# A change to a kernel

A Trainium2 kernel in raw Bass. Each change is traced through the code before it is run; then its result is given, and at the end why.

## The inputs

From the reference program:

~~~python
kernel_name = 'mk_macaron_d1_jaxref_r4_6227c6'
_drawn_inputs = setup_inputs
def setup_inputs(seed: int=0):
    np.random.seed(seed)
    _w = jnp.asarray
    def _L0_attn_setup():
        import jax, jax.numpy as jnp
        import numpy as np
        LAMBDA_0 = 1.0
        EPS = 1e-06
        key = jax.random.key(seed)
        ks = jax.random.split(key, 5)
        B, T, D, H = (4, 512, 256, 128)
        x = jax.random.normal(ks[0], (B, T, D), dtype=jnp.float32)
        Wq = jax.random.normal(ks[1], (H, D), dtype=jnp.float32) * D ** (-0.5)
        Wk = jax.random.normal(ks[2], (H, D), dtype=jnp.float32) * D ** (-0.5)
        Wv = jax.random.normal(ks[3], (H, D), dtype=jnp.float32) * D ** (-0.5)
        Wo = jax.random.normal(ks[4], (D, H), dtype=jnp.float32) * H ** (-0.5)
        bq = jnp.zeros((H,), jnp.float32)
        bk = jnp.zeros((H,), jnp.float32)
        bv = jnp.zeros((H,), jnp.float32)
        bo = jnp.zeros((D,), jnp.float32)
        return {'x': x, 'Wq': Wq, 'bq': bq, 'Wk': Wk, 'bk': bk, 'Wv': Wv, 'bv': bv, 'Wo': Wo, 'bo': bo}
    _L0_attn_in = _L0_attn_setup()
    def _L0_ffn_setup():
        import jax, jax.numpy as jnp
        import numpy as np
        EMB = 256
        FF = 4 * EMB
        def _ternary(w):
            scale = jnp.maximum(jnp.mean(jnp.abs(w)), 1e-08)
            w_t = jnp.clip(jnp.round(w / scale), -1.0, 1.0)
            return w + jax.lax.stop_gradient(w_t - w)
        key = jax.random.key(seed)
        kx, k1, k2, kb1, kb2 = jax.random.split(key, 5)
        x = jax.random.normal(kx, (4, 512, EMB), dtype=jnp.float32)
        lim1 = 1.0 / np.sqrt(EMB)
        lim2 = 1.0 / np.sqrt(FF)
        W1 = jax.random.uniform(k1, (FF, EMB), jnp.float32, -lim1, lim1)
        b1 = jax.random.uniform(kb1, (FF,), jnp.float32, -lim1, lim1)
        W2 = jax.random.uniform(k2, (EMB, FF), jnp.float32, -lim2, lim2)
        b2 = jax.random.uniform(kb2, (EMB,), jnp.float32, -lim2, lim2)
        return {'x': x, 'W1': W1, 'b1': b1, 'W2': W2, 'b2': b2}
    _L0_ffn_in = _L0_ffn_setup()
    _d = {'L0_attn_x': _L0_attn_in['x'], 'L0_attn_Wq': _L0_attn_in['Wq'], 'L0_attn_bq': _L0_attn_in['bq'], 'L0_attn_Wk': _L0_attn_in['Wk'], 'L0_attn_bk': _L0_attn_in['bk'], 'L0_attn_Wv': _L0_attn_in['Wv'], 'L0_attn_bv': _L0_attn_in['bv'], 'L0_attn_Wo': _L0_attn_in['Wo'], 'L0_attn_bo': _L0_attn_in['bo'], 'L0_ffn_W1': _L0_ffn_in['W1'], 'L0_ffn_b1': _L0_ffn_in['b1'], 'L0_ffn_W2': _L0_ffn_in['W2'], 'L0_ffn_b2': _L0_ffn_in['b2']}
    _x0 = _d['L0_attn_x']
    _d['L0_attn_x'] = jax.random.normal(jax.random.fold_in(jax.random.key(seed), 1), (8, 1024, 256), dtype=_x0.dtype)
    del _x0
    return _d
def setup_inputs(seed=0):
    import zlib
    import numpy as np
    out = dict(_drawn_inputs(seed))
    spreads = {'L0_attn_bq': (0.0, 0.1),
     'L0_attn_bk': (0.0, 0.1),
     'L0_attn_bv': (0.0, 0.1),
     'L0_attn_bo': (0.0, 2.0)}
    factors = {'L0_ffn_b1': 8.0, 'L0_ffn_b2': 200.0}
    for name, (base, spread) in spreads.items():
        noise = np.random.default_rng([zlib.crc32(name.encode()), seed]).standard_normal(out[name].shape)
        drawn = base * np.exp(spread * noise) if base else spread * noise
        out[name] = jnp.asarray(drawn.astype(out[name].dtype))
    for name, factor in factors.items():
        out[name] = (out[name] * factor).astype(out[name].dtype)
    return out
~~~

## The kernel

This version passes the check below. Parts that the changes do not touch are left out, as marked.

~~~python
# ... lines 1 to 4 stand in the diff
F16 = mybir.dt.float16
ALU = mybir.AluOpType
ACT = mybir.ActivationFunctionType
AX_X = mybir.AxisListType.X
P = 128
BATCH, T, D = 8, 1024, 256
H = 128
FF = 1024
DC = D // P
FC = FF // P
TOKENS = BATCH * T
BLOCK = 512
BT = BLOCK // P
NBLOCK = TOKENS // BLOCK
CHUNKS = T // P
NP = BATCH * CHUNKS
GROUP = 4
NG = NP // GROUP
HC = CHUNKS // 2
NSTEP = 2 * BATCH
LN_EPS = 1e-5
NORM_EPS = 1e-6
W = 32
RW = W // 2
NW = P // W
# ... lines 30 to 35 stand in the diff
    def later(self, k):
        p = self.s + k
        return Step(self.pair + p // 2, p % 2)
def steps(eng, count, body, head=3, tail=1):
    for n in range(head):
        body(Step(n // 2, n % 2))
    with eng.Fori(head // 2, (count - tail) // 2) as m:
        body(Step(m, 1))
        body(Step(m + 1, 0))
    for n in range(count - tail, count):
        body(Step(n // 2, n % 2))
def is_first(st):
    return isinstance(st.n, int) and st.n == 0
def is_last(st, count):
    return isinstance(st.n, int) and st.n == count - 1
def constants(nc, ctx, c):
    def sb(name, shape, dt=F32):
        return ctx.enter_context(nc.sbuf_tensor(name, shape, dt))
    c.w1 = sb("w1_ternary", [P, DC, FF], F16)
    c.w2 = sb("w2_ternary", [P, FC, D], F16)
    c.b1 = sb("b1_columns", [P, FC])
    c.hb2 = sb("half_b2_rows", [P, D])
    c.ident = sb("ident", [P, P])
    c.ident16 = sb("ident16", [P, P], F16)
    c.causal = sb("causal", [P, P])
    c.minus_half = sb("minus_half", [P, BT])
    c.eps = sb("ln_eps", [P, BT])
    c.plus_half = sb("plus_half", [P, BT])
    c.R = [sb(f"lane_rows{i}", [P, W, 2 * W]) for i in range(2)]
    c.lane_ident = sb("lane_ident", [P, RW, W])
class Preparation:
    def __init__(self, nc, ctx, a, c, ps):
        def tmp(name, shape, dt=F32):
            return ctx.enter_context(nc.sbuf_tensor(name, shape, dt))
        def sem(name):
            return ctx.enter_context(nc.semaphore(name))
        self.nc, self.a, self.c = nc, a, c
        self.raw = [tmp("w1_raw", [P, DC * FF]), tmp("w2_raw", [P, FC * D])]
        self.tern = [c.w1[:].rearrange("p c f -> p (c f)"), c.w2[:].rearrange("p c d -> p (c d)")]
        self.absw = tmp("abs_w", [P, 2, 2048])
        self.part = tmp("partial_sums", [P, 2, 32])
# ... lines 77 to 93 left out
    def load(self, sp, i):
        view = self.a["W2T" if i else "W1T"].rearrange("(c p) f -> p c f", p=P)
        sp.dma_start(self.raw[i][:].rearrange("p (c f) -> p c f", c=FC if i else DC), view
# ... lines 97 to 108 left out
    def link(self, v, ins):
        self.links += 1
        ins.then_inc(self.dve, 1)
        v.wait_ge(self.dve, self.links)
    def sums(self, v, i):
        nc = self.nc
        for h in range(2):
            v.wait_ge(self.abs_done, 2 * i + h + 1)
            ins = nc.vector.tensor_reduce(
                self.part[:, i, 16 * h:16 * h + 16],
                self.absw[:, i, 1024 * h:1024 * h + 1024].rearrange("p (a b) -> p a b", b=64), AX_X, ALU.add)
        self.link(v, ins)
        nc.vector.tensor_reduce(self.colsum[:, i:i + 1], self.part[:, i], AX_X, ALU.add).then_inc(self.sums_done, 1)
# ... lines 122 to 133 left out
                                                  ALU.is_lt))
    def ternary(self, v, i):
        nc, thr = self.nc, self.thr
        nc.vector.scalar_tensor_tensor(out=self.tern[i], in0=self.raw[i][:], scalar=thr[:, 0, i:i + 1],
                                       in1=self.below[:, i], op0=ALU.is_gt, op1=ALU.subtract
                                       ).then_inc(self.ready[i], 1)
    def constants(self, pool):
        nc, c = self.nc, self.c
        nc.gpsimd.memset(c.minus_half[:], -0.5)
        nc.gpsimd.memset(c.eps[:], LN_EPS)
        nc.gpsimd.memset(c.plus_half[:], 0.5)
        nc.gpsimd.memset(self.mean_w[:], 1.0 / (FF * D))
        nc.gpsimd.memset(c.ident[:], 0.0)
        nc.gpsimd.memset(c.causal[:], 1.0).then_inc(self.pool, 1)
        pool.wait_ge(self.pool, 1)
        nc.gpsimd.affine_select(out=c.ident[:], in_=c.ident[:], compare_op=ALU.not_equal, fill=1.0,
                                base=0, pattern=[[1, P]], channel_multiplier=-1)
        nc.gpsimd.affine_select(out=c.causal[:], in_=c.causal[:], compare_op=ALU.is_ge, fill=0.0,
                                base=0, pattern=[[1, P]], channel_multiplier=-1).then_inc(self.pool, 1)
        pool.wait_ge(self.pool, 2)
        nc.gpsimd.tensor_copy(c.ident16[:], c.ident[:]).then_inc(self.consts_done, 1)
        pool.wait_ge(self.consts_done, 1)
    def leaf_constants(self, pool):
        nc, c = self.nc, self.c
        nc.gpsimd.memset(c.lane_ident[:], 0.0)
        for i in range(2):
            nc.gpsimd.memset(c.R[i][:], 0.0).then_inc(self.pool, 1)
        pool.wait_ge(self.pool, 4)
        for h in range(2):
            half = c.lane_ident[h * NP:(h + 1) * NP]
            nc.gpsimd.affine_select(out=half, in_=half, compare_op=ALU.not_equal, fill=1.0, base=h,
                                    pattern=[[2, RW], [-1, W]], channel_multiplier=0).then_inc(self.pool, 1)
        pool.wait_ge(self.pool, 6)
def feed_forward(nc, name, src, dst, c, a=None):
    x_v = src.rearrange("(n p t) d -> n p t d", p=P, t=BT)
    o_v = dst.rearrange("(n p t) d -> n p t d", p=P, t=BT)
    with ExitStack() as ctx:
        def sb(what, shape, dt=F32):
# ... lines 172 to 179 stand in the diff
        mv = sb("mean_var", [P, BT, 2])
        ve = sb("var_eps", [P, BT])
        rstd = sb("rstd", [P, BT])
# ... lines 183 to 195 stand in the diff
        bn_done = sem("bn_done")
        stats_done = sem("stats_done")
        ve_done = sem("ve_done")
        rstd_done = sem("rstd_done")
        xn_done = sem("xn_done")
# ... lines 201 to 208 stand in the diff
        y_done = sem("y_done")
# ... lines 210 to 215 stand in the diff
            steps(eng, NBLOCK, step, tail=3)
        with nc.Block() as block:
            @block.sync
            def _(sp):
                def load(st):
                    if not (isinstance(st.n, int) and st.n < 2):
# ... lines 222 to 228 stand in the diff
                if prep:
                    prep.load(sp, 0)
# ... lines 231 to 236 stand in the diff
                def stats(st):
                    v.wait_ge(x_in[st.s], 16 * (st.pair + 1))
                    for t in range(BT):
                        i = nc.vector.bn_stats(bn[:, t], x[st.s][:, t])
                    i.then_inc(bn_done, 1)
                    v.wait_ge(bn_done, st.n + 1)
                    wait(v, rstd_done, st.n)
                    nc.vector.memset(gate[:], 0.0)
                    for t in range(BT):
                        i = nc.vector.bn_aggr(mv[:, t], bn[:, t])
                    i.then_inc(stats_done, 1)
                def normalise(st):
                    v.wait_ge(rstd_done, st.n + 1)
                    wait(v, xh_done, st.n)
                    wait(v, xl_done, st.n)
                    for t in range(BT):
                        i = nc.vector.tensor_scalar(xn[:, t], x[st.s][:, t], mv[:, t, 0:1], rstd[:, t:t + 1],
                                                    ALU.subtract, ALU.mult)
                    i.then_inc(xn_done, 1)
                def rest(st, f):
                    v.wait_ge(g_done, FC * st.n + f + 1)
                    if f == 0:
# ... lines 259 to 269 stand in the diff
                        v.wait_ge(xb_done, st.n + 1)
                        wait(v, stored[st.s], st.pair * 16)
                    nc.vector.scalar_tensor_tensor(out=xo[st.s][:, t], in0=ps_y[t % 2][:], scalar=0.5,
                                                   in1=xb[st.s][:, t], op0=ALU.mult, op1=ALU.add
                                                   ).then_inc(xo_done, 1)
                def step(st):
                    first, last, prev = is_first(st), is_last(st, NBLOCK), st.later(-1)
                    if not last:
                        normalise(st.later(1))
                    for f in range(FC):
                        rest(st, f)
                        if not first and f in (2, 4, 6):
                            finish(prev, (f - 2) // 2)
                        if first and prep:
                            if f == 1:
                                prep.threshold(v, 1)
                            elif f == 4:
# ... lines 287 to 294 stand in the diff
                        finish(prev, BT - 1)
                stats(Step(0, 0))
                if prep:
                    prep.sums(v, 0)
                normalise(Step(0, 0))
                if prep:
                    prep.threshold(v, 0)
# ... lines 302 to 308 stand in the diff
                    finish(Step((NBLOCK - 1) // 2, (NBLOCK - 1) % 2), t)
            @block.gpsimd
            def _(pool):
                def rsqrt(st):
                    pool.wait_ge(stats_done, st.n + 1)
                    nc.gpsimd.tensor_tensor(ve[:], mv[:, :, 1], c.eps[:], ALU.add).then_inc(ve_done, 1)
                    pool.wait_ge(ve_done, st.n + 1)
                    wait(pool, xn_done, st.n)
# ... lines 317 to 323 stand in the diff
                    wait(pool, xo_done, BT * (st.n - 1)) if not is_first(st) else None
                    nc.gpsimd.tensor_tensor(xb[st.s][:], x[st.s][:],
                                            c.hb2[:].unsqueeze(1).to_broadcast([P, BT, D]),
                                            ALU.add).then_inc(xb_done, 1)
                def step(st):
                    if not is_last(st, NBLOCK):
                        split(st.later(1))
                    add_bias(st)
                    if two_ahead(st):
                        rsqrt(st.later(2))
                if prep:
                    prep.constants(pool)
                rsqrt(Step(0, 0))
                split(Step(0, 0))
                if prep:
                    pool.wait_ge(xl_done, 1)
                    prep.leaf_constants(pool)
                    pool.wait_ge(prep.hb2_done, 1)
                rsqrt(Step(0, 1))
                run(pool, step)
            @block.scalar
# ... lines 345 to 351 stand in the diff
                    if f == 0:
                        wait(act, y_done, BT * (st.n - 1)) if not is_first(st) else None
                    nc.scalar.activation(hh[st.s][:, f], ps_h[f % 4][:], ACT.Gelu, bias=c.b1[:, f:f + 1])
                    nc.scalar.activation(ps_h[f % 4][:], ps_h[f % 4][:], ACT.Gelu,
                                         bias=c.b1[:, f:f + 1]).then_inc(g_done, 1)
                def store(st):
                    wait(act, xo_done, BT * (st.n + 1))
                    act.dma_start(o_v[st.n], xo[st.s][:]).then_inc(stored[st.s], 16)
                def step(st):
                    late = st.later(-2)
                    for f in range(FC):
                        gelu(st, f)
                        if f == 2 and not (isinstance(st.n, int) and st.n < 2):
                            store(late)
                        if f == 0 and not is_last(st, NBLOCK):
                            high(st.later(1))
                if prep:
                    prep.absolute(act)
                high(Step(0, 0))
                run(act, step)
                store(Step(NBLOCK // 2 - 1, 0))
                store(Step(NBLOCK // 2 - 1, 1))
                for s in range(2):
# ... lines 375 to 399 stand in the diff
                def second_product(st, t, half):
                    if t == 0 and half == 0:
                        pe.wait_ge(hl_done, FC * (st.n + 1))
                        if prep and is_first(st):
                            pe.wait_ge(prep.ready[1], 1)
                    if half == 0 and not (is_first(st) and t < 2):
                        pe.wait_ge(xo_done, BT * st.n + t - 1)
                    for f in range(half * FC // 2, (half + 1) * FC // 2):
                        for part in (hh, hl):
                            ins = nc.tensor.matmul(ps_y[t % 2][:], part[st.s][:, f, t * P:(t + 1) * P], c.w2[:, f],
                                                   start=(f == 0 and part is hh), stop=(f == FC - 1 and part is hl))
                    if half:
                        ins.then_inc(y_done, 1)
                def step(st):
                    first, last, prev = is_first(st), is_last(st, NBLOCK), st.later(-1)
                    for f in range(FC):
# ... lines 416 to 428 stand in the diff
                run(pe, step)
                for t in range(BT):
                    for half in range(2):
                        second_product(Step((NBLOCK - 1) // 2, (NBLOCK - 1) % 2), t, half)
def keys(nc, x1, m, c, a):
    x_v = x1.rearrange("(n c t) d -> n t c d", c=HC, t=P)
    uT_v = m.uT.rearrange("(c b) i j -> b i c j", b=BATCH)
    with ExitStack() as ctx:
        def sb(what, shape, dt=F32):
            return ctx.enter_context(nc.sbuf_tensor(f"keys_{what}", shape, dt))
        def psum(what, shape, dt=F32):
            return ctx.enter_context(nc.psum_tensor(f"keys_{what}", shape, dt))
        def sem(what):
            return ctx.enter_context(nc.semaphore(f"keys_{what}"))
        w = sb("wk", [P, DC, H])
        bias = sb("bk", [P, H])
        x = [sb(f"x{s}", [P, HC, D]) for s in range(2)]
        bn = sb("bn", [P, HC, 6])
        gate, no_sum = sb("gate", [P, 1]), sb("no_sum", [P, 1])
        mv = sb("mean_var", [P, HC, 2])
        ve = sb("var_eps", [P, HC])
        rstd = sb("rstd", [P, HC])
        xn = sb("xn", [P, HC, D])
        aT = [sb(f"aT{s}", [P, HC, DC, P]) for s in range(2)]
        k = [sb(f"k{s}", [P, HC, H]) for s in range(2)]
        junk = sb("junk", [P, HC, H])
        ksq = sb("k_squared", [P, HC])
        norm = sb("k_norm", [P, HC])
        norm_eps = sb("k_norm_eps", [P, HC])
        rnorm = sb("k_norm_inverse", [P, HC])
        u = [sb(f"u{s}", [P, HC, H]) for s in range(2)]
        uT = [sb(f"uT{s}", [P, HC, P]) for s in range(2)]
        ps_a = psum("ps_a", [P, HC, DC, P])
        ps_k = [psum(f"ps_k{s}", [P, HC, H]) for s in range(2)]
        ps_u = psum("ps_u", [P, HC, P])
        ps_p = [psum(f"ps_p{s}", [P, HC, P]) for s in range(2)]
        w_in = sem("w_in")
# ... lines 466 to 487 left out
        def stage(st, lag, what):
            at = st.later(lag)
            if not isinstance(at.n, int) or 0 <= at.n < NSTEP:
                what(at)
        def run(eng, step, tail=4):
            steps(eng, NSTEP + 3, step, head=5, tail=tail)
        with nc.Block() as block:
            @block.sync
            def _(sp):
# ... lines 497 to 503 left out
                def store_u(st):
                    sp.wait_ge(uT_done, st.n + 1)
                    sp.dma_start(uT_v[st.pair, :, HC * st.s:HC * st.s + HC], uT[st.s][:]
                                 ).then_inc(uT_stored[st.s], 16)
                def step(st):
                    stage(st, 2, load)
                    stage(st, -1, store_a)
                    stage(st, -3, store_u)
# ... lines 512 to 515 left out
                run(sp, step, tail=6)
# ... lines 517 to 520 left out
            def _(v):
                def stats(st):
                    v.wait_ge(x_in[st.s], 16 * (st.pair + 1))
# ... lines 524 to 540 left out
                def add_bias(st):
                    v.wait_ge(product_done, st.n + 1)
                    if not is_first(st):
# ... lines 544 to 557 left out
                def prefix(st, j):
                    if j == 0:
                        v.wait_ge(p_done, st.n + 1)
                        if is_first(st):
# ... lines 562 to 567 left out
                    nc.vector.tensor_tensor(m.KK[:, bass.ds(st.pair + (chunk + 1) * BATCH, 1), :],
                                            ps_p[st.s][:, j:j + 1], m.KK[:, bass.ds(st.pair + chunk * BATCH, 1), :],
                                            ALU.add).then_inc(kk_done, 1)
                def step(st):
                    def sums(j):
                        stage(st, -3, lambda x: prefix(x, j))
                    stage(st, 0, normalise)
                    stage(st, 1, stats)
                    stage(st, -2, add_eps)
                    sums(0)
                    stage(st, 1, aggregate)
                    stage(st, -2, invert)
                    sums(1)
                    sums(2)
                    stage(st, -1, add_bias)
                    sums(3)
# ... lines 584 to 589 left out
                run(v, step)
            @block.gpsimd
            def _(pool):
# ... lines 593 to 602 left out
                def step(st):
                    stage(st, 1, rsqrt)
                    stage(st, -1, root)
                rsqrt(Step(0, 0))
                run(pool, step)
            @block.scalar
            def _(act):
                def copy_aT(st):
                    act.wait_ge(ta_done, st.n + 1)
                    if not is_first(st):
                        wait(act, product_done, st.n - 1)
                    wait(act, aT_stored[st.s], 16 * st.pair)
# ... lines 615 to 623 left out
                def scale_u(st):
                    act.wait_ge(rnorm_done, st.n + 1)
                    if not is_first(st):
# ... lines 627 to 630 left out
                def copy_uT(st):
                    act.wait_ge(tu_done, st.n + 1)
                    wait(act, uT_stored[st.s], 16 * st.pair)
                    nc.scalar.activation(uT[st.s][:], ps_u[:], ACT.Copy).then_inc(uT_done, 1)
                def step(st):
                    stage(st, -3, copy_uT)
                    stage(st, 0, copy_aT)
                    stage(st, -2, scale_u)
                    stage(st, -1, squares)
                run(act, step)
            @block.tensor
            def _(pe):
                def turn_a(st):
                    pe.wait_ge(xn_done, st.n + 1)
                    wait(pe, aT_done, 2 * st.n)
                    for j in range(HC):
                        for d in range(DC):
                            i = nc.tensor.transpose(ps_a[:, j, d], xn[:, j, d * P:(d + 1) * P], c.ident[:])
                    i.then_inc(ta_done, 1)
                def product(st):
                    pe.wait_ge(aT_done, 2 * (st.n + 1))
                    if not is_first(st):
                        wait(pe, k_done, st.n - 1)
                    for j in range(HC):
                        for d in range(DC):
                            i = nc.tensor.matmul(ps_k[st.s][:, j], aT[st.s][:, j, d], w[:, d],
                                                 start=(d == 0), stop=(d == DC - 1))
# ... lines 658 to 663 left out
                def squares(st):
                    pe.wait_ge(u_done, st.n + 1)
                    if not is_first(st):
# ... lines 667 to 670 left out
                def step(st):
                    stage(st, -3, squares)
                    stage(st, -3, turn_u)
                    stage(st, 0, turn_a)
                    stage(st, -1, product)
                pe.wait_ge(w_in, 32)
                run(pe, step)
LEAF_IN, LEAF_OUT, TURN_N, SCHUR, FIRST, ROWS, COLUMNS, QV, DOTS = (
    "leaf in", "leaf out", "turn n", "schur", "first", "rows", "columns", "qv", "dots")
# ... lines 680 to 692 left out
BANKS = 4
# ... lines 694 to 705 left out
class Fills:
    def __init__(self, plan):
        self.start, self.users = [], []
        for kind, _, w in plan:
            self.start.append(len(self.users))
# ... lines 711 to 717 left out
def factorise(nc, name, end, m, c, a=None):
# ... lines 719 to 721 left out
    with ExitStack() as ctx:
        def sb(what, shape, dt=F32):
            return ctx.enter_context(nc.sbuf_tensor(f"{name}_{what}", shape, dt))
        def psum(what, shape, dt=F32):
            return ctx.enter_context(nc.psum_tensor(f"{name}_{what}", shape, dt))
        def sem(what):
            return ctx.enter_context(nc.semaphore(f"{name}_{what}"))
# ... lines 729 to 733 left out
        if first_time:
            wqv = sb("wqv", [P, DC, 2, H])
# ... lines 736 to 738 left out
            aT = [sb(f"aT{s}", [P, HC, DC, P]) for s in range(2)]
# ... lines 740 to 746 left out
        ps_lane = psum("ps_lane", [P, 2, 512])
        M = ps_lane[:].rearrange("p a (b x) -> p (a b) x", x=2 * W)
        ps = [psum(f"ps{i}", [P, 512]) for i in range(BANKS)]
        ps_q = psum("ps_q", [P, HC, P])
        ps_v = psum("ps_v", [P, HC, H])
# ... lines 752 to 778 left out
        def yds_before(index):
            return sum(groups_of(w)[1] for kind, _, w in plan[:index] if kind == SCHUR)
        with nc.Block() as block:
            @block.sync
            def _(sp):
# ... lines 784 to 812 left out
            def _(pool):
# ... lines 814 to 833 left out
                if first_time:
                    nc.gpsimd.memset(ones[:], 1.0).then_inc(ones_done, 1)
                    pool.wait_ge(w_in, 64)
                    for index, (kind, o, w) in enumerate(plan):
# ... lines 838 to 843 left out
            def _(v):
                links = [0]
                def note(ins):
                    links[0] += 1
                    ins.then_inc(chain, 1)
# ... lines 849 to 933 left out
                for index, (kind, o, w) in enumerate(plan):
# ... lines 935 to 941 left out
            def _(act):
# ... lines 943 to 986 left out
                for index, (kind, o, w) in enumerate(plan):
# ... lines 988 to 1008 left out
            def _(pe):
                def free(fill):
                    last = fill - BANKS
                    if last >= 0:
                        user = fills.users[last]
                        pe.wait_ge(act_emptied if user == "act" else dve_emptied,
                                   fills.emptied(last + 1, user))
# ... lines 1016 to 1029 left out
                def turn(fill, source, final=None):
                    to = free(fill)
                    for k in range(8):
                        if final:
                            pe.wait_ge(row_done, final(k))
                        i = nc.tensor.transpose(to[0:W, k * NP:(k + 1) * NP], source(k), c.ident[0:NP, 0:NP])
                    i.then_inc(filled, 1)
                def leaf_out(first, o):
                    r = leaf_number(o)
                    for q in range(4):
                        turn(first + q, lambda k: c.R[r % 2][0:NP, 8 * q + k, W:],
# ... lines 1041 to 1044 left out
                def turn_n(first, o):
                    for q in range(4):
                        turn(first + q, lambda k: c.R[leaf_number(o) % 2][0:NP, :, W + 8 * q + k])
# ... lines 1048 to 1071 left out
                def qv(n):
# ... lines 1073 to 1076 left out
                    for d in range(DC):
                        i = nc.tensor.matmul(ps_q[:], wqv[:, d, 0], aT[s][:, :, d], start=(d == 0), stop=(d == DC - 1))
# ... lines 1079 to 1081 left out
                    for j in range(HC):
                        for d in range(DC):
                            i = nc.tensor.matmul(ps_v[:, j], aT[s][:, j, d], wqv[:, d, 1],
                                                 start=(d == 0), stop=(d == DC - 1))
# ... lines 1086 to 1106 left out
                for index, (kind, o, w) in enumerate(plan):
# ... lines 1108 to 1130 left out
def gram(nc, m, c):
    uT_v, UA_v = (y.rearrange("(g k) i j -> g i k j", k=GROUP) for y in (m.uT, m.UA))
    with ExitStack() as ctx:
        def sb(what, shape, dt=F32):
            return ctx.enter_context(nc.sbuf_tensor(f"gram_{what}", shape, dt))
        def psum(what):
            return [ctx.enter_context(nc.psum_tensor(f"gram_{what}{i}", [P, GROUP, P], F32)) for i in range(2)]
        def sem(what):
            return ctx.enter_context(nc.semaphore(f"gram_{what}"))
# ... lines 1140 to 1142 left out
        ps_a, ps_w, ps_g, ps_u = (psum(x) for x in ("ps_a", "ps_w", "ps_g", "ps_u"))
# ... lines 1144 to 1149 left out
        with nc.Block() as block:
            @block.sync
            def _(sp):
# ... lines 1153 to 1160 left out
                def step(st):
                    if not is_last(st, NG):
                        load_a(st.later(1))
                        load_b(st.later(1))
# ... lines 1165 to 1168 left out
            def _(v):
                def scale(st):
                    if not is_first(st):
# ... lines 1172 to 1175 left out
                def copy_w(st):
                    v.wait_ge(w_done, st.n + 1)
                    if not is_first(st):
# ... lines 1179 to 1186 left out
                def step(st):
                    if not isinstance(st.n, int) or st.n + 2 < NG:
                        scale(st.later(2))
                    copy_w(st)
                    if not is_first(st):
                        add_identity(st.later(-1))
# ... lines 1193 to 1197 left out
            def _(act):
                def copy_a(st):
                    act.wait_ge(a_done, st.n + 1)
                    if not is_first(st):
                        wait(act, w_done, st.n - 1)
                    nc.scalar.activation(A[st.s][:], ps_a[st.s][:], ACT.Copy).then_inc(A_done, 1)
                def copy_ua(st):
                    act.wait_ge(u_done, st.n + 1)
                    wait(act, stored[st.s], 16 * st.pair)
# ... lines 1207 to 1210 left out
                def step(st):
                    if not is_last(st, NG):
                        copy_a(st.later(1))
                    if not is_first(st):
                        copy_ua(st.later(-1))
                        store(st.later(-1))
# ... lines 1217 to 1223 left out
            def _(pe):
                def inverse(st):
                    pe.wait_ge(td_done, st.n + 1)
                    if not is_first(st):
# ... lines 1228 to 1232 left out
                def times_u(st):
                    pe.wait_ge(ua_in[st.s], 16 * (st.pair + 1))
                    pe.wait_ge(A_done, st.n + 1)
                    if not is_first(st):
# ... lines 1237 to 1240 left out
                def products(st):
                    pe.wait_ge(ub_in[st.s], 16 * (st.pair + 1))
                    pe.wait_ge(W_done, st.n + 1)
                    if not is_first(st):
# ... lines 1245 to 1252 left out
                def step(st):
                    if not is_last(st, NG):
                        inverse(st.later(1))
                    times_u(st)
                    if not is_first(st):
                        products(st.later(-1))
# ... lines 1259 to 1261 left out
def outputs(nc, x1, x2, m, c, a):
    x_v, o_v = (y.rearrange("(b c t) d -> c t b d", b=BATCH, t=P) for y in (x1, x2))
    UA_v, qT_v, v_v = (y.rearrange("(g k) i j -> g i k j", k=GROUP) for y in (m.UA, m.qT, m.v))
    with ExitStack() as ctx:
        def sb(what, shape, dt=F32):
            return ctx.enter_context(nc.sbuf_tensor(f"out_{what}", shape, dt))
        def psum(what, shape):
            return ctx.enter_context(nc.psum_tensor(f"out_{what}", shape, F32))
        def sem(what):
            return ctx.enter_context(nc.semaphore(f"out_{what}"))
# ... lines 1272 to 1280 left out
        ps_z, ps_s, ps_n, ps_o, ps_m = (psum(y, group) for y in ("ps_z", "ps_s", "ps_n", "ps_o", "ps_m"))
        ps_r = psum("ps_r", wide)
# ... lines 1283 to 1291 left out
        with nc.Block() as block:
            @block.sync
            def _(sp):
# ... lines 1295 to 1300 left out
                def load_rest(st):
                    load(st, qT, qT_v[st.n], q_in, o_done)
                    load(st, v0, v_v[st.n], v_in, vd_done)
                    load(st, x, x_v[st.pair, :, GROUP * st.s:GROUP * st.s + GROUP], x_in, xb_done)
                def step(st):
                    if not is_last(st, NG):
                        load_rest(st.later(1))
                    if not isinstance(st.n, int) or st.n + 2 < NG:
                        load_ua(st.later(2))
# ... lines 1310 to 1316 left out
            def _(pool):
                def scale_v(st):
                    pool.wait_ge(v_in[st.s], 16 * (st.pair + 1))
                    pool.wait_ge(dcol_done, st.n + 1)
                    if not is_first(st):
# ... lines 1322 to 1324 left out
                def add_bias(st):
                    pool.wait_ge(x_in[st.s], 16 * (st.pair + 1))
                    if not is_first(st):
# ... lines 1328 to 1330 left out
                def step(st):
                    if not is_last(st, NG):
                        scale_v(st.later(1))
                    add_bias(st)
# ... lines 1335 to 1338 left out
            def _(v):
                def pick_d(st):
                    if not is_first(st):
# ... lines 1342 to 1344 left out
                def mask(st):
                    v.wait_ge(s_done, st.n + 1)
                    if not is_first(st):
# ... lines 1348 to 1353 left out
                def residual(st):
                    v.wait_ge(r_done, st.n + 1)
                    v.wait_ge(xb_done, st.n + 1)
                    wait(v, stored[st.s], 16 * st.pair)
                    nc.vector.tensor_tensor(xo[st.s][:], ps_r[:], xb[st.s][:], ALU.add).then_inc(xo_done, 1)
                def step(st):
                    if not is_last(st, NG):
                        pick_d(st.later(1))
                    mask(st)
                    if not is_first(st):
                        residual(st.later(-1))
                    update(st)
# ... lines 1366 to 1379 left out
            def _(act):
                def copy(st, dst, src, made, used, done):
                    act.wait_ge(made, st.n + 1)
                    if not is_first(st):
                        wait(act, used, st.n - 1)
                    nc.scalar.activation(dst[st.s][:], src[:], ACT.Copy).then_inc(done, 1)
                def store(st):
                    act.wait_ge(xo_done, st.n + 1)
                    act.dma_start(o_v[st.pair, :, GROUP * st.s:GROUP * st.s + GROUP], xo[st.s][:]
                                  ).then_inc(stored[st.s], 16)
                def step(st):
                    if not is_last(st, NG):
                        copy(st.later(1), zT, ps_z, z_done, n_done, zT_done)
                    copy(st, zn, ps_n, n_done, m_done, zn_done)
                    if not is_first(st):
                        store(st.later(-1))
                    copy(st, oT, ps_o, o_done, r_done, oT_done)
# ... lines 1397 to 1402 left out
            def _(pe):
                def z_product(st):
                    pe.wait_ge(UA_in[st.s], 16 * (st.pair + 1))
# ... lines 1406 to 1410 left out
                def scores(st):
                    pe.wait_ge(zT_done, st.n + 1)
                    pe.wait_ge(q_in[st.s], 16 * (st.pair + 1))
# ... lines 1414 to 1421 left out
                def attend(st):
# ... lines 1423 to 1425 left out
                    if is_first(st):
# ... lines 1427 to 1438 left out
                def project_out(st):
                    if is_first(st):
# ... lines 1441 to 1446 left out
                def step(st):
                    if not is_last(st, NG):
                        z_product(st.later(1))
                    scores(st)
                    if not is_first(st):
                        project_out(st.later(-1))
                    attend(st)
# ... lines 1454 to 1458 left out
def macaron(nc, a, out):
# ... lines 1460 to 1464 left out
    m.aT = dram("aT_scratch", (NSTEP, P, HC, DC, P))
    with ExitStack() as ctx:
        c = Names()
        constants(nc, ctx, c)
        feed_forward(nc, "ffn1", a["x"], x1, c, a)
        with ExitStack() as own:
            m.KK, m.Tn, m.Tt = (own.enter_context(nc.sbuf_tensor(n, [P, NP, P], F32)) for n in ("KK", "Tn", "Tt"))
            m.dinv, m.ndinv = (own.enter_context(nc.sbuf_tensor(n, [P, NP], F32)) for n in ("dinv", "minus_dinv"))
            m.knorm, m.uq = (own.enter_context(nc.sbuf_tensor(n, [P, NP], F32)) for n in ("k_norms", "u_dot_q"))
# ... lines 1474 to 1479 left out
def kernel(**inputs):
    import numpy as np
    import concourse.bacc as bacc
    from concourse import mybir as _mybir
    from concourse.bass_utils import run_bass_kernel_spmd
    g = {k.replace("L0_", ""): np.asarray(v) for k, v in inputs.items()}
    laid = {
# ... lines 1487 to 1489 left out
        "b1": g["ffn_b1"].reshape(FC, P).T,
# ... lines 1491 to 1505 left out
~~~

## The check

Each version is built for the chip and then run in the instruction-level simulator with its race detector on. The run must end, and the outputs must be finite and agree with the reference within bounds. A version can fail by a data race, a semaphore race, a deadlock, NaN or inf, wrong values, a read of memory that it has not written, or a refusal by the build. The simulator fills memory that was never written with NaN and refuses most reads of bytes that still belong to an earlier tile. The race detector takes semaphore waits and drains, with what follows from them, as order. Queue order serves between TensorE's matmuls and transposes, except in the row-tile case below; on another engine it does not order a compute instruction's write after an earlier compute instruction's read, whatever the distance. It also counts as data races, when nothing orders them, two engines on one PSUM bank and 32-partition quadrant, reads included; two matmuls from different row tiles of one tiling mode into one bank and quadrant; and two Pool instructions in which different Q7 cores both read or both write the same 16 partitions, the cores being counted from each operand's start partition. A wait on an engine's compute instruction covers its earlier compute instructions. Most reads of SBUF or PSUM bytes last written under another tensor's name are refused, padding included.

## Change 1, to the kernel above

~~~diff
--- before.py
+++ after.py
@@ -1,4 +1,4 @@
-from contextlib import ExitStack
+from contextlib import ExitStack, contextmanager
 import concourse.bass as bass
 from concourse import mybir
 F32 = mybir.dt.float32
@@ -30,6 +30,14 @@
 def wait(eng, sem, value):
     if not isinstance(value, int) or value > 0:
         eng.wait_ge(sem, value)
+@contextmanager
+def semaphores(nc, prefix):
+    taken = []
+    def sem(what):
+        taken.append(nc.alloc_semaphore(name=prefix + what))
+        return taken[-1]
+    yield sem
+    nc.clear_and_free_semaphores(taken)
 class Step:
     def __init__(self, pair, parity):
         self.pair, self.s, self.n = pair, parity, pair * 2 + parity
@@ -172,8 +180,7 @@
             return ctx.enter_context(nc.sbuf_tensor(f"{name}_{what}", shape, dt))
         def psum(what, shape, dt=F32):
             return ctx.enter_context(nc.psum_tensor(f"{name}_{what}", shape, dt))
-        def sem(what):
-            return ctx.enter_context(nc.semaphore(f"{name}_{what}"))
+        sem = ctx.enter_context(semaphores(nc, f"{name}_"))
         x = [sb(f"x{s}", [P, BT, D]) for s in range(2)]
         bn = sb("bn", [P, BT, 6])
         gate = sb("gate", [P, 1])
@@ -183,13 +190,12 @@
         xn = sb("xn", [P, BT, D])
         xh = sb("xn_high", [P, BT, D], F16)
         xl = sb("xn_rest", [P, BT, D], F16)
-        xTh = [sb(f"xT_high{s}", [P, DC, BLOCK], F16) for s in range(2)]
-        xTl = [sb(f"xT_rest{s}", [P, DC, BLOCK], F16) for s in range(2)]
+        xTh = [sb(f"xT_high{s}", [P, BT, DC, P], F16) for s in range(2)]
+        xTl = [sb(f"xT_rest{s}", [P, BT, DC, P], F16) for s in range(2)]
         hh = [sb(f"h_high{s}", [P, FC, BLOCK], F16) for s in range(2)]
         hl = [sb(f"h_rest{s}", [P, FC, BLOCK], F16) for s in range(2)]
         xb = [sb(f"x_plus_bias{s}", [P, BT, D]) for s in range(2)]
         xo = [sb(f"x_out{s}", [P, BT, D]) for s in range(2)]
-        ps_t = [psum(f"ps_t{i}", [P, DC, BLOCK], F16) for i in range(2)]
         ps_h = [psum(f"ps_h{i}", [P, BLOCK]) for i in range(4)]
         ps_y = [psum(f"ps_y{i}", [P, D]) for i in range(2)]
         x_in = [sem(f"x_in{s}") for s in range(2)]
@@ -201,8 +207,8 @@
         xh_done = sem("xh_done")
         xl_done = sem("xl_done")
         xb_done = sem("xb_done")
-        tr_done = sem("tr_done")
-        xT_done = sem("xT_done")
+        turned_high = [sem(f"turned_high{s}") for s in range(2)]
+        turned_rest = [sem(f"turned_rest{s}") for s in range(2)]
         h_done = sem("h_done")
         g_done = sem("g_done")
         hl_done = sem("hl_done")
@@ -210,6 +216,10 @@
         xo_done = sem("xo_done")
         stored = [sem(f"stored{s}") for s in range(2)]
         prep = Preparation(nc, ctx, a, c, [y[:, 0:1] for y in ps_y]) if a is not None else None
+        def turned(eng, st, part):
+            if not is_first(st):
+                before = st.later(-1)
+                eng.wait_ge(part[before.s], 16 * (before.pair + 1))
         def two_ahead(st):
             return not isinstance(st.n, int) or st.n + 2 < NBLOCK
         def run(eng, step):
@@ -222,7 +232,18 @@
                         wait(sp, xn_done, st.n - 1)
                         wait(sp, xb_done, st.n - 1)
                     sp.dma_start(x[st.s][:], x_v[st.n]).then_inc(x_in[st.s], 16)
-                def step(st):
+                def turn(st):
+                    sp.wait_ge(xh_done, st.n + 1)
+                    if not is_first(st):
+                        wait(sp, h_done, FC * (st.n - 1))
+                    sp.dma_start_transpose(xTh[st.s][:].rearrange("p t d x -> p (t d) x"),
+                                           xh[:].rearrange("p t d -> p (t d)")).then_inc(turned_high[st.s], 16)
+                    sp.wait_ge(xl_done, st.n + 1)
+                    sp.dma_start_transpose(xTl[st.s][:].rearrange("p t d x -> p (t d) x"),
+                                           xl[:].rearrange("p t d -> p (t d)")).then_inc(turned_rest[st.s], 16)
+                def step(st):
+                    if not is_last(st, NBLOCK):
+                        turn(st.later(1))
                     if two_ahead(st):
                         load(st.later(2))
                 load(Step(0, 0))
@@ -231,6 +252,7 @@
                     prep.load(sp, 1)
                     prep.load_small(sp)
                 load(Step(0, 1))
+                turn(Step(0, 0))
                 run(sp, step)
             @block.vector
             def _(v):
@@ -259,11 +281,6 @@
                         wait(v, y_done, BT * (st.n - 1)) if not is_first(st) else None
                     nc.vector.tensor_tensor(hl[st.s][:, f], ps_h[f % 4][:], hh[st.s][:, f],
                                             ALU.subtract).then_inc(hl_done, 1)
-                def copy_xT(st):
-                    v.wait_ge(tr_done, st.n + 1)
-                    wait(v, h_done, FC * (st.n - 1)) if not is_first(st) else None
-                    nc.vector.tensor_copy(xTh[st.s][:], ps_t[0][:]).then_inc(xT_done, 1)
-                    nc.vector.tensor_copy(xTl[st.s][:], ps_t[1][:]).then_inc(xT_done, 1)
                 def finish(st, t):
                     v.wait_ge(y_done, BT * st.n + t + 1)
                     if t == 0:
@@ -287,8 +304,6 @@
                                 prep.compare(v, 1)
                             elif f == 6:
                                 prep.ternary(v, 1)
-                        if f == 5 and not last:
-                            copy_xT(st.later(1))
                         if f == 6 and two_ahead(st):
                             stats(st.later(2))
                     if not first:
@@ -302,7 +317,6 @@
                     prep.compare(v, 0)
                     prep.ternary(v, 0)
                     prep.sums(v, 1)
-                copy_xT(Step(0, 0))
                 stats(Step(0, 1))
                 run(v, step)
                 for t in range(BT):
@@ -317,7 +331,7 @@
                     nc.gpsimd.tensor_tensor(rstd[:], ve[:], c.minus_half[:], ALU.pow).then_inc(rstd_done, 1)
                 def split(st):
                     pool.wait_ge(xh_done, st.n + 1)
-                    wait(pool, tr_done, st.n)
+                    turned(pool, st, turned_rest)
                     nc.gpsimd.tensor_tensor(xl[:], xn[:], xh[:], ALU.subtract).then_inc(xl_done, 1)
                 def add_bias(st):
                     pool.wait_ge(x_in[st.s], 16 * (st.pair + 1))
@@ -345,7 +359,7 @@
             def _(act):
                 def high(st):
                     act.wait_ge(xn_done, st.n + 1)
-                    wait(act, tr_done, st.n)
+                    turned(act, st, turned_high)
                     nc.scalar.activation(xh[:], xn[:], ACT.Copy).then_inc(xh_done, 1)
                 def gelu(st, f):
                     act.wait_ge(h_done, FC * st.n + f + 1)
@@ -375,25 +389,16 @@
                     act.wait_ge(stored[s], 16 * NBLOCK // 2)
             @block.tensor
             def _(pe):
-                def turn(st):
-                    pe.wait_ge(xh_done, st.n + 1)
-                    pe.wait_ge(xl_done, st.n + 1)
-                    wait(pe, xT_done, 2 * st.n)
-                    for i, part in enumerate((xh, xl)):
-                        for d in range(DC):
-                            for t in range(BT):
-                                ins = nc.tensor.transpose(ps_t[i][:, d, t * P:(t + 1) * P],
-                                                          part[:, t, d * P:(d + 1) * P], c.ident16[:])
-                    ins.then_inc(tr_done, 1)
                 def first_product(st, f):
                     if f == 0:
-                        pe.wait_ge(xT_done, 2 * (st.n + 1))
+                        pe.wait_ge(turned_high[st.s], 16 * (st.pair + 1))
+                        pe.wait_ge(turned_rest[st.s], 16 * (st.pair + 1))
                     if not (is_first(st) and f < 4):
                         pe.wait_ge(hl_done, FC * st.n + f - 3)
                     k = 0
                     for d in range(DC):
                         for part in (xTh, xTl):
-                            ins = nc.tensor.matmul(ps_h[f % 4][:], c.w1[:, d, f * P:(f + 1) * P], part[st.s][:, d],
+                            ins = nc.tensor.matmul(ps_h[f % 4][:], c.w1[:, d, f * P:(f + 1) * P], part[st.s][:, :, d],
                                                    start=(k == 0), stop=(k == 2 * DC - 1))
                             k += 1
                     ins.then_inc(h_done, 1)
@@ -416,13 +421,10 @@
                         first_product(st, f)
                         if not first and f > 0:
                             second_product(prev, (f - 1) // 2, (f - 1) % 2)
-                        if f == 5 and not last:
-                            turn(st.later(1))
                     if not first:
                         second_product(prev, BT - 1, 1)
                 if prep:
                     prep.mean(pe, 0)
-                turn(Step(0, 0))
                 if prep:
                     prep.mean(pe, 1)
                     pe.wait_ge(prep.ready[0], 1)
~~~

### Trace

1. Diff in order.
 - Import of `contextmanager`.
 - New `semaphores`: `alloc_semaphore` per name, one `clear_and_free_semaphores(taken)` on exit.
 - `feed_forward` takes its `sem` from it; `Preparation` keeps `nc.semaphore`.
 - `xTh`/`xTl` become `[P, BT, DC, P]`; `ps_t` goes.
 - `tr_done`, `xT_done` give way to `turned_high[2]`, `turned_rest[2]`; helper `turned`.
 - SP gains `turn` (two `dma_start_transpose`), first in each `step`, and `turn(Step(0, 0))` after `load(Step(0, 1))`.
 - Vector loses `copy_xT`; PE loses its `turn`.
 - `split` waits on `turned_rest`, `high` on `turned_high`.
 - `first_product` waits on both and reads `part[st.s][:, :, d]`.

2. Shapes. Input `xh[:].rearrange("p t d -> p (t d)")` is [128, 1024] fp16. Output `"p t d x -> p (t d) x"` is [128, 8, 128]. Transposing block c = 2t+d puts feature d*128+p on partition p and token x of subtile t along the row. `part[:, :, d]` is then [128, 4, 128], step 256, giving column t*128+x. The old layout wrote `ps_t[i][:, d, t * P:(t + 1) * P]`, the same column order, so w1's chunk d meets the right features. N = 512 fp32 fills one bank. Each buffer stays 1024 fp16, 2048 bytes per partition, so SBUF does not grow. The output view `ps_h[f % 4][:]` is two-dimensional against a three-dimensional moving operand; counts agree at 512 and the order is the same.

3. Is the DMA legal? The Trainium skill's DMA page asks for HWDGE, 2-byte elements, a partition count that is a multiple of 16, SBUF as destination and 32-byte alignment. SP, fp16, 128 partitions and whole buffers fit. Its warning about corruption concerns two transposing streams; here SP alone transposes, and act's DMAs are plain stores.

4. Does DMA n read finished data? `sp.wait_ge(xh_done, st.n + 1)` precedes the high transpose, `sp.wait_ge(xl_done, st.n + 1)` the other. Block 0 waits for 1, block 7 for 8, block 15 for 16. Both are attached to the producing instructions.

5. Can `xh` be overwritten too early? It has two readers: the high DMA and Pool's `split`, which subtracts it. `high(n)` now waits only for the DMA of n-1, and that DMA can end before `split(n-1)`. The removed `tr_done` covered the second reader. Does another line? `high(n)` also has `act.wait_ge(xn_done, st.n + 1)`, and `normalise(n)` makes that increment after `wait(v, xl_done, st.n)`. For n = 5, xl_done must be 5, so `split(4)` is complete before xn(5), hence before xh(5). The chain through semaphores holds.

6. `xl` is written by `split(n)` and read only by the rest DMA. `turned` for n = 1 waits `turned_rest[0] >= 16`; for n = 2 `turned_rest[1] >= 16`; for n = 15 `turned_rest[0] >= 128`, block 14 being pair 7. In the loop, `Step(m + 1, 0).later(-1)` gives pair m, parity 1, so 16*(m+1), correct.

7. `xTh[s]`, `xTl[s]` are overwritten by turn n, last read by `first_product(n-2)`. The wait `FC * (st.n - 1)` is 8 at n = 2, 48 at n = 7 and 112 at n = 15: exactly all eight increments of each block to n-2. At n = 1 it is zero and skipped, the slot being fresh. The rest DMA sits behind the same wait on SP.

8. Are the DMA counts unambiguous? Turn n+2 on `turned_high[s]` follows h_done of block n, whose `first_product` already waited for 16 per pair on both. Act's wait in `high(n+1)` precedes xh_done for n+2, which turn n+2 needs; Pool's wait in `split(n+1)` precedes xl_done for n+2 likewise. So only one DMA per semaphore is in flight, as the skill's DMA page requires for a count to identify a transfer.

9. Deadlock: SP now has turn(n+1) ahead of load(n+2). Turn(n+1) needs `normalise(n+1)` at the top of Vector's step n, `high(n+1)` after `gelu(n, 0)`, and `split(n+1)` at the top of Pool's step n. Normalise(n+1) needs rstd n+2 from Pool's step n-1, needing stats(n+1) from load(n+1), already issued in SP's step n-1. Gelu(n, 0) needs first_product(n, 0), needing turn(n). Its h_done count needs only block n-1. Vector's `stats(st.later(2))` at f = 6 needs load(n+2), which needs turn(n+1) merely issued; also xn_done n+1 and xb_done n+1, from `add_bias(n)`, which waits for xo_done 4*(n-1), reached in Vector's step n-1. No cycle.

10. Prologue: both x loads, weight loads and small loads are issued before turn(0). Act runs `absolute`, then `high(0)`; Pool runs `split(0)` before its hb2 wait. PE goes mean 0, mean 1, wait for ready; mean 1 needs Vector's `sums(v, 1)`, which no longer has a copy behind it but still comes after ternary 0. Vector's chain waits on PE's mean 0, already first. It drains.

11. Tail: steps 13, 14, 15 are unrolled; turn(15) is issued in step 14, and `is_last` stops step 15. Removed waits elsewhere: PE's xh/xl waits reach it now through turned counts. `ident16` loses its reader here, harmless. Removing two whole-bank `ps_t` tensors keeps `ps_h` bank-aligned and `ps_y` placed relative to them.

12. The clear: `semaphores` is entered first, so its exit runs last, after the Block and after the prep semaphores leave. Are increments pending? x_in is waited by stats, turned counts of 14 and 15 by first_product, stored by act's closing wait; engine semaphores are raised before the Block ends. What orders the clear against the next phase's reuse of these numbers lies in the builder; the skill does not say. The unchanged phases leave `nc.semaphore` contexts at the same place, right after their Block, so the point of clearing is not new.

13. Forecast: no printed line fails. The riskiest access is `high`'s overwrite of `xh` against `split`'s read, closed by `wait(v, xl_done, st.n)` before xn_done. What remains is the batched clear and the transpose's three-dimensional output; a pass is expected.

Verdict before the run: it passes the check (chance of passing: 77 in 100).

### Result

The version failed with a semaphore race.

~~~text
SemaphoreRace: SP (I-2103) increments semaphore 101:keys_x_in0 from 0 to 16 but is not ordered after Pool (I-2099), which cleared it: on hardware the increment may land before that and be discarded.
~~~

## Trying a fix

The message sets Pool's clear, I-2099, against SP's increment, I-2103, of semaphore 101, `keys_x_in0`, from 0 to 16. The new `semaphores` ends with `nc.clear_and_free_semaphores(taken)`. It is entered before the other contexts, so this clear comes after the Block and after the preparation's semaphores. The freed numbers are then available to `keys`, whose SP likely starts by loading x and raising `keys_x_in0`. SP waits for nothing that Pool does after the clear, so the 16 may land first and be discarded. Step 12 left this order to the builder and wrongly took it as unchanged. A repair can hold every engine's next phase behind the clear. A barrier after it, inside the helper, serves both the first feed-forward and any later one, and keeps the batched clear.

~~~diff
--- before.py
+++ after.py
@@ -39,4 +39,5 @@
     yield sem
     nc.clear_and_free_semaphores(taken)
+    nc.all_engine_barrier()
 class Step:
     def __init__(self, pair, parity):
~~~

After the barrier, SP cannot issue the load that raises `keys_x_in0` until Pool has passed its clear; the other four engines are ordered likewise. It stands outside the Block, where all engines meet, so it should bring no deadlock, and it changes neither counts nor memory. The risks are the builder's name for the barrier, a clear that also needs one in front of it, and a later fault in the transposes that this race hid. A pass is likely. Chance of passing: 83 in 100.

The patched version passed the check.

The run confirms that a barrier behind the clear removes the reported race; it was not run on a chip. The patch cures the fault, keeps the batched clear and the transposes, and gives up any overlap of the next phase's start with the clear. Every use of the helper is covered, since the barrier stands inside it. That SP waits for nothing of Pool's and begins with the x load is a guess at left-out lines, as is the forecast's claim that all engines meet at the Block's end.

## Why change 1 failed

The rule that decides the case is the message's own: an increment not ordered after the clear may land first and be discarded. The Trainium skill's architecture page agrees that engines run in parallel and are ordered only through semaphores. The run saw the value start at 0, so the clear came first there; nothing enforced it.

Before the change the removed `ctx.enter_context(nc.semaphore(f"{name}_{what}"))` gave the check no such race. Whether that context clears or orders its release is not printed.

A chip would be harmed on an unlucky schedule: with the increment lost, Vector's `v.wait_ge(x_in[st.s], 16 * (st.pair + 1))` in `keys` would lack 16 and likely wait for ever.

The trace in hindsight. Step 12 reached the place and closed it wrongly. It asked what orders the clear against reuse of the numbers, then answered that the other phases leave their `nc.semaphore` contexts at the same point, "so the point of clearing is not new". That assumed, unchecked, that leaving `nc.semaphore` clears the semaphores as calling `nc.clear_and_free_semaphores(taken)` does.

The same step tested only one side: that increments of the old phase had ended. The other side is the first increment of the next owner. In the failing version the clear is the helper's last line, and no wait or barrier follows it there; the patched version adds a barrier.

Step 13 then listed "the batched clear" only as a remaining doubt and ranked the `xh` overwrite above it. That overwrite is indeed closed as step 5 says. The counts recomputed in steps 6, 7 and 9 hold.

To carry over. When a change replaces the way semaphores are released with an explicit clear, check both sides: that the old increments and waits have ended before it, and that a wait or barrier orders it before the next owner's first increment, a DMA's completion included.
